# A change to a kernel

A Trainium2 kernel in Tile for eight cores. Each change is traced through the code before it is run; then its result is given, and at the end why.

## The inputs

From the reference program:

~~~python
kernel_name = 'mk_recurrent_d1_jaxref_r8_1aa4d4'
_drawn_inputs = setup_float32
def setup_float32(seed: int=0):
    np.random.seed(seed)
    _w = jnp.asarray
    def _L0_attn_setup():
        import jax, jax.numpy as jnp
        import numpy as np
        DIM = 128
        DIM_HEADS = 128
        HEADS = 8
        DHEAD = DIM_HEADS // HEADS
        EPS = 1e-06
        def _l2norm(t, axis=-1):
            n = jnp.sqrt(jnp.sum(t * t, axis=axis, keepdims=True))
            return t / jnp.maximum(n, 1e-12)
        key = jax.random.key(0)
        k1, k2, k3 = jax.random.split(key, 3)
        x = jax.random.normal(k1, (8, 512, DIM), dtype=jnp.float32)
        norm_weight = jnp.ones((DIM,), dtype=jnp.float32)
        w_qkv = jax.random.normal(k2, (3 * DIM_HEADS, DIM), dtype=jnp.float32) * (1.0 / np.sqrt(DIM))
        temperature = jnp.zeros((HEADS, 1, 1), dtype=jnp.float32)
        w_out = jax.random.normal(k3, (DIM, DIM_HEADS), dtype=jnp.float32) * (1.0 / np.sqrt(DIM_HEADS))
        return {'x': x, 'norm_weight': norm_weight, 'w_qkv': w_qkv, 'temperature': temperature, 'w_out': w_out}
    _L0_attn_in = _L0_attn_setup()
    def _L0_ffn_setup():
        import jax, jax.numpy as jnp
        import numpy as np
        B, S, D, E, F = (2, 256, 128, 8, 512)
        key = jax.random.key(0)
        ks = jax.random.split(key, 4)
        return {'hidden_states': jax.random.normal(ks[0], (B, S, D), dtype=jnp.float32), 'Wr': jax.random.normal(ks[1], (D, E), dtype=jnp.float32) * (1.0 / np.sqrt(D)), 'W1': jax.random.normal(ks[2], (E, D, F), dtype=jnp.float32) * (1.0 / np.sqrt(D)), 'b1': jnp.zeros((E, F), dtype=jnp.float32), 'W2': jax.random.normal(ks[3], (E, F, D), dtype=jnp.float32) * (1.0 / np.sqrt(F)), 'b2': jnp.zeros((E, D), dtype=jnp.float32)}
    _L0_ffn_in = _L0_ffn_setup()
    _d = {'L0_attn_x': _L0_attn_in['x'], 'L0_attn_norm_weight': _L0_attn_in['norm_weight'], 'L0_attn_w_qkv': _L0_attn_in['w_qkv'], 'L0_attn_temperature': _L0_attn_in['temperature'], 'L0_attn_w_out': _L0_attn_in['w_out'], 'L0_ffn_Wr': _L0_ffn_in['Wr'], 'L0_ffn_W1': _L0_ffn_in['W1'], 'L0_ffn_b1': _L0_ffn_in['b1'], 'L0_ffn_W2': _L0_ffn_in['W2'], 'L0_ffn_b2': _L0_ffn_in['b2']}
    _x0 = _d['L0_attn_x']
    _d['L0_attn_x'] = jax.random.normal(jax.random.fold_in(jax.random.key(0), 1), (2, 1024, 128), dtype=_x0.dtype)
    del _x0
    return _d
def setup_float32(seed=0):
    import zlib
    import numpy as np
    out = dict(_drawn_inputs(seed))
    spreads = {'L0_attn_norm_weight': (1.0, 0.6),
     'L0_attn_temperature': (0.0, 2.0),
     'L0_ffn_b1': (0.0, 0.8),
     'L0_ffn_b2': (0.0, 0.8)}
    factors = {}
    for name, (base, spread) in spreads.items():
        noise = np.random.default_rng([zlib.crc32(name.encode()), seed]).standard_normal(out[name].shape)
        drawn = base * np.exp(spread * noise) if base else spread * noise
        out[name] = jnp.asarray(drawn.astype(out[name].dtype))
    for name, factor in factors.items():
        out[name] = (out[name] * factor).astype(out[name].dtype)
    return out
def setup_inputs():
    return {k: jnp.asarray(v).astype(jnp.bfloat16) for k, v in setup_float32(0).items()}
~~~

## The kernel

This version passes the check below.

~~~python
from contextlib import ExitStack
import numpy as np
from concourse import bass, mybir
from concourse.libnrt import get_dma_mask_from_physical, logical_to_physical_core_id, PhysicalAddress
F32 = mybir.dt.float32
F16 = mybir.dt.float16
BF = mybir.dt.bfloat16
I32 = mybir.dt.int32
ACT = mybir.ActivationFunctionType
ALU = mybir.AluOpType
AX = mybir.AxisListType
ENG = mybir.EngineType
NE, FF, D, C = 8, 512, 128, 64
NS = NE * C
ROUNDS = 256 // C
FULL = int(np.float32(C).view(np.int32))
def input_shard_spec():
    return {"L0_attn_x": ("core_a", ("core_b", "hbm"), None)}
def kernel(tc, ins, outs):
    nc = tc.nc
    x, out = ins["L0_attn_x"], outs[0]
    wr, w1, w2 = ins["L0_ffn_Wr"], ins["L0_ffn_W1"], ins["L0_ffn_W2"]
    b1, b2 = ins["L0_ffn_b1"], ins["L0_ffn_b2"]
    wqkv, wout = ins["L0_attn_w_qkv"], ins["L0_attn_w_out"]
    nw, temp = ins["L0_attn_norm_weight"], ins["L0_attn_temperature"]
    V, S, G, T = nc.vector, nc.scalar, nc.gpsimd, nc.tensor
    with (
        tc.sbuf_pool(name="wk", bufs=1) as wk,
        tc.psum_pool(name="ps", bufs=8) as psp,
        tc.manual_schedule(engines={ENG.PE, ENG.Activation, ENG.DVE, ENG.Pool, ENG.SP}),
    ):
        def mm(o, l, r, **k):
            k.setdefault("start", True)
            k.setdefault("stop", True)
            T.matmul(o, lhsT=l, rhs=r, **k)
        def core(arm):
            first = arm.logical - arm.logical % 8
            return arm.logical % 8, lambda q: logical_to_physical_core_id(first + q, arm.node_id_4, trn_type="TRN2")
        def psum(shape, dt, name):
            return psp.tile(shape, dt, name=name, tag="ps")
        def sb(shape, dt, name):
            return wk.tile(shape, dt, name=name)
        x_sb = sb([128, 2, D], BF, "x_sb")
        wr_sb = sb([128, NE], BF, "wr_sb")
        wq_sb = sb([128, 3, D], BF, "wq_sb")
        wo_sb = sb([128, D], BF, "wo_sb")
        b1w = sb([128, FF], BF, "b1w")
        b2r = sb([128, D], BF, "b2r")
        nw_sb = sb([128, 1], BF, "nw_sb")
        tp_sb = sb([128, 1], BF, "tp_sb")
        w1_sb = [sb([128, 2, FF], BF, f"w1_{k}") for k in range(4)]
        w2_sb = [sb([128, 2, 4, D], BF, f"w2_{k}") for k in range(4)]
        def w1_load(k):
            nc.sync.dma_start(out=w1_sb[k][:], in_=w1[2 * k:2 * k + 2].rearrange("e d f -> d e f"))
        def w2_load(k, h=None):
            if h is None:
                nc.sync.dma_start(out=w2_sb[k][:], in_=w2[2 * k:2 * k + 2].rearrange("e (p c) d -> p e c d", c=4))
            else:
                c = slice(2 * h, 2 * h + 2)
                nc.sync.dma_start(out=w2_sb[k][:, :, c], in_=w2[2 * k:2 * k + 2].rearrange("e (p c) d -> p e c d", c=4)[:, :, c])
        nc.sync.dma_start(out=x_sb[:], in_=x.rearrange("o (p j) d -> p (o j) d", j=2))
        nc.sync.dma_start(out=wr_sb[:], in_=wr[:, :])
        nc.sync.dma_start(out=wq_sb[:], in_=wqkv.rearrange("(p t) c -> p t c", t=3))
        w1_load(0)
        w1_load(1)
        nc.sync.dma_start(out=b1w[64:72, :], in_=b1[:, :])
        nc.sync.dma_start(out=b1w[96:104, :], in_=b1[:, :])
        w1_load(2)
        w1_load(3)
        NP = 34
        gall = sb([128, 4, NP], F32, "gall")
        every = sb([128, 8, 2 * D], BF, "every")
        ident = sb([128, 128], BF, "ident")
        ones = sb([128, 128], BF, "ones")
        nones = sb([128, 128], BF, "nones")
        cm = sb([128, 128], BF, "cm")
        tri = sb([128, 128], BF, "tri")
        one = sb([1, 1], F32, "one")
        ee = sb([128, 1], F32, "ee")
        ev = sb([128, 2], F32, "ev")
        base = sb([1, 2, NE], BF, "base")
        G.iota(base[:], pattern=[[0, 2], [-256, NE]], base=2048, channel_multiplier=0, allow_small_or_imprecise_dtypes=True)
        V.memset(one[:], 1.0)
        V.memset(ident[:], 1.0)
        G.affine_select(out=ident[:], in_=ident[:], compare_op=ALU.is_equal, fill=0.0, base=0,
                        pattern=[[-1, 128]], channel_multiplier=1)
        G.dma_start(out=nw_sb[:], in_=nw.rearrange("(p o) -> p o", o=1))
        tv = temp[:, :, 0]
        G.dma_start(out=tp_sb[:], in_=bass.AP(tensor=tv.tensor, offset=tv.offset, ap=[[1, 8], [0, 16], [1, 1]]))
        for g in range(2):
            G.dma_start(out=b1w[32 * g:32 * g + 8, :], in_=b1[:, :])
        V.memset(ones[:], 1.0)
        V.memset(ee[:], 2.718281828459045)
        V.memset(ev[:], -0.5)
        V.memset(every[:, 1:8, :], 0.0)
        far = sb([128, NP], F32, "far")
        V.memset(far[:], 0.0)
        warm = sb([1, 1], F32, "warm")
        S.activation(warm[:], one[:], ACT.Gelu)
        for t, f in ((cm, 1.0 / 128.0), (tri, -1.0), (nones, -1.0), (b2r, 0.0)):
            S.mul(t[:], ones[:], f)
        nc.sync.dma_start(out=b2r[0:NE, :], in_=b2[:, :])
        w2_load(0)
        def w2_part(r, h):
            nc.sync.dma_start(out=w2_sb[1][r, h], in_=w2[2 + h].rearrange("(p c) d -> p c d", c=4)[r])
        w2_part(slice(0, 64), 0)
        eb = sb([128, 8, 1], BF, "eb")
        V.reduce_max(eb[:, :, 0], ident[:].rearrange("p (g r) -> p r g", g=4)[:, 0:8, :], axis=AX.X)
        own = sb([128, 2, 1], F32, "own")
        V.reduce_sum(own[:, :, 0], ident[:].rearrange("p (a b j) -> p b a j", b=2, j=16), axis=AX.XY)
        V.tensor_scalar(far[:, 0:32].rearrange("p (b j) -> p b j", b=2), own[:].broadcast_to([128, 2, 16]), 1e14, -1e14,
                        ALU.mult, ALU.add)
        exchanges = ExitStack()
        cc = exchanges.enter_context(tc.collective(replica_groups=[list(range(8))], shared_outs=[gall[:, 0:3, :], every[:]], sems=3))
        st = sb([128, 2, 6], F32, "st")
        mv = sb([128, 2, 2], F32, "mv")
        var = mv[:, :, 1]
        pp = psum([128, 2, NE], F32, "p_p")
        pxT = psum([128, 256], F32, "p_xT")
        pw = psum([128, NE], F32, "p_w")
        mm(pp[:], ones[0:1, :], base[:], stop=False)
        pk = psum([128, 512], F32, "p_keep")
        def keep(n):
            mm(pk[:, 0:n], ones[:], ones[:, 0:1].broadcast_to([128, n]))
        for n in (512, 512, 256, 128):
            keep(n)
        for j in range(2):
            mm(pxT[:, j * 128:(j + 1) * 128], x_sb[:, j, :], ident[:])
            V.bn_stats(st[:, j, :], x_sb[:, j, :])
        keep(256)
        mm(pw[:], cm[:], wr_sb[:])
        keep(256)
        keep(256)
        xT = sb([128, 256], BF, "xT")
        S.copy(xT[:], pxT[:])
        nxc = sb([128, 2, D], BF, "nxc")
        xr = sb([128, 2, D], BF, "xr")
        for j in range(2):
            V.bn_aggr(mv[:, j, :], st[:, j, :])
            S.activation(nxc[:, j, :], x_sb[:, j, :], ACT.Identity, bias=mv[:, j, 0:1], scale=-1.0)
        nwf = sb([128, 1], F32, "nwf")
        S.copy(nwf[:], nw_sb[:])
        vv = sb([128, 2, 2], F32, "vv")
        V.tensor_scalar(vv[:, 1, :], var, 1.0 + 1e-6, 1e-11, ALU.mult, ALU.add)
        wrc = sb([128, 2, NE], BF, "wrc")
        wrf = sb([128, NE], F32, "wrf")
        V.tensor_tensor(wrc[:, 0, :], wr_sb[:], pw[:], ALU.subtract)
        V.tensor_tensor(wrf[:], wr_sb[:], pw[:], ALU.subtract)
        r2 = sb([128, 2], F32, "r2")
        V.reciprocal(r2[:], vv[:, 1, :])
        V.tensor_tensor(wrc[:, 1, :], wrf[:], wrc[:, 0, :], ALU.subtract)
        rs = sb([128, 2, 2], F32, "rs")
        G.tensor_scalar(vv[:, 0, :], var, 1e-5, None, ALU.add)
        G.affine_select(out=tri[:], in_=tri[:], compare_op=ALU.is_ge, fill=0.0, base=-1,
                        pattern=[[1, 128]], channel_multiplier=-1)
        G.tensor_tensor(rs[:, 0, :], vv[:, 0, :], ev[:], ALU.pow)
        ion = sb([128, NE, C], F16, "ion")
        G.iota(ion[:], pattern=[[-256, NE], [-1, C]], base=2048, channel_multiplier=0, allow_small_or_imprecise_dtypes=True)
        tpf = sb([128, 1], F32, "tpf")
        G.tensor_copy(tpf[:], tp_sb[:])
        et = sb([128, 1], F32, "et")
        G.tensor_tensor(et[:], ee[:], tpf[:], ALU.pow)
        bm = sb([128, 4, 32], BF, "bm")
        G.memset(bm[:], 0.0)
        for g in range(4):
            G.memset(bm[32 * g:32 * g + 32, g, :], 1.0)
        G.tensor_tensor(rs[:, 1, :], vv[:, 1, :], ev[:], ALU.pow)
        pwT = psum([128, 3, D], F32, "p_wT")
        for t in range(3):
            mm(pwT[:, t, :], wq_sb[:, t, :], ident[:])
        pl = psum([128, 2, NE], F32, "p_l")
        for j in range(2):
            for i in range(2):
                mm(pl[:, j, :], xT[:, j * 128:(j + 1) * 128], wrc[:, i, :], start=i == 0, stop=i == 1)
        mx = sb([128, 2, 1], F32, "mx")
        for j in range(2):
            V.tensor_scalar(xr[:, j, :], x_sb[:, j, :], mv[:, j, 0:1], r2[:, j:j + 1], ALU.subtract, ALU.mult)
        V.reduce_max(mx[:, :, 0], pl[:], axis=AX.X)
        pg = psum([128, 128], F32, "p_gram")
        keep(256)
        for j in range(2):
            mm(pg[:], nxc[:, j, :], xr[:, j, :], start=j == 0, stop=j == 1)
            keep((96, 288)[j])
        wT = sb([128, 3 * D], BF, "wT")
        wTv = wT[:].rearrange("c (p t) -> c t p", t=3)
        S.mul(wTv[:, :, 0:86], pwT[:, :, 0:86], nwf[:])
        gram = sb([128, 128], BF, "gram")
        S.mul(gram[:], pg[:], -1.0)
        mask = sb([128, 2, NE], BF, "mask")
        V.tensor_tensor(mask[:], pl[:], mx[:].broadcast_to([128, 2, NE]), ALU.is_equal)
        lc = sb([128, 2, NE], F32, "lc")
        S.copy(lc[:], pl[:])
        mm(pp[:], tri[:], mask[:], start=False, stop=False)
        mm(pp[:, 1, :], nones[:], mask[:, 0, :], start=False)
        pct = psum([128, NE], F32, "p_ct")
        for j in range(2):
            mm(pct[:], ones[:], mask[:, j, :], start=j == 0, stop=j == 1)
        pxc = psum([128, 256], BF, "p_xcT")
        for j in range(2):
            T.transpose(pxc[:, j * 128:(j + 1) * 128], nxc[:, j, :], ident[:])
        ptk = psum([128, 128], F32, "p_tk")
        mm(ptk[:], gram[:], wT[:, D:2 * D])
        ptqk = psum([128, 2 * D], F32, "p_tqk")
        mm(ptqk[:], gram[:], wT[:, 0:2 * D])
        xcT = sb([128, 256], BF, "xcT")
        S.mul(xcT[:], pxc[:], -1.0)
        xn = sb([128, 2, D], BF, "xn")
        for j in range(2):
            V.tensor_scalar(xn[:, j, :], nxc[:, j, :], rs[:, 0, j:j + 1], -1.0, ALU.mult, ALU.mult)
        cd = sb([128, 2, NE], F32, "cd")
        code = sb([128, 2], F32, "code")
        for j in range(2):
            V.tensor_tensor_reduce(out=cd[:, j, :], in0=pp[:, j, :], in1=mask[:, j, :], scale=1.0, scalar=0.0,
                                   op0=ALU.mult, op1=ALU.max, accum_out=code[:, j:j + 1])
        flag = sb([1, 1], F32, "flag")
        V.reduce_max(flag[:], pct[0:1, :], axis=AX.X)
        phs = {}
        def banks(phs):
            for q in range(2):
                for g in range(4):
                    h, cp = g // 2, g % 2
                    r = slice(32 * g, 32 * g + 8)
                    mm(phs[h, cp][:, q, :], b1w[r, 2 * cp + q::4], eb[r, 4 * h:4 * h + 4, :].broadcast_to([8, 4, C]), start=q == 0, stop=False)
        for h in range(2):
            for cp in range(2):
                phs[h, cp] = psum([128, 2, 256], F32, f"ph{h}{cp}")
        banks(phs)
        oh = sb([128, 2, NS], BF, "oh")
        ionf = ion[:].rearrange("p e c -> p (e c)")
        def one_hot(h, j):
            s = slice(h * 256, h * 256 + 256)
            V.tensor_scalar(oh[:, j, s], ionf[:, s], code[:, j:j + 1], None, ALU.is_equal)
        t1k = sb([128, 128], BF, "t1k")
        S.copy(t1k[:], ptk[:])
        S.mul(wTv[:, :, 86:128], pwT[:, :, 86:128], nwf[:])
        sq = sb([128, 2, D], BF, "sq")
        one_hot(0, 0)
        V.tensor_tensor(sq[:].rearrange("p t d -> p (t d)"), wT[:, 0:2 * D], ptqk[:], ALU.mult)
        S.copy(w2_sb[1][0:1, 1, 0, 0:1], gram[0:1, 0:1])
        w2_part(slice(0, 128), 1)
        w2_load(2)
        w2_part(slice(64, 128), 0)
        for h in range(2):
            w2_load(3, h)
        nc.sync.dma_start(out=wo_sb[:], in_=wout[:, :])
        one_hot(0, 1)
        one_hot(1, 0)
        def gather(ps, o_, h, js=range(2)):
            for j in js:
                mm(ps[:], xn[:, j, :], o_[:, j, h * 256:(h + 1) * 256], start=j == 0, stop=j == 1)
        pS = psum([128, NP], F32, "p_s")
        for g in range(4):
            r = slice(32 * g, 32 * g + 32)
            mm(pS[r, 0:32], wT[:, r], t1k[:, r])
        psel = [psum([128, 256], F32, f"p_sel{h}") for h in range(2)]
        for t in range(2):
            mm(pS[:, 32 + t:33 + t], sq[:, t, :], ones[:, 0:1])
        gather(psel[0], oh, 0)
        pay = gall[:, 3, :]
        V.tensor_tensor(pay, pS[:], far[:], ALU.add)
        one_hot(1, 1)
        xs = sb([128, NS], BF, "xs")
        S.copy(xs[:, 0:256], psel[0][:])
        ly = sb([128, 2, NE], F32, "ly")
        for j in range(2):
            V.tensor_scalar(ly[:, j, :], lc[:, j, :], mx[:, j, :], rs[:, 0, j:j + 1], ALU.subtract, ALU.mult)
        th = sb([128, 2, NE], F32, "th")
        ht = sb([128, 2, 4, 256], BF, "ht")
        def up(ph, ht_, xs_, h, cp):
            for q in range(2):
                c = 2 * cp + q
                for e in range(4 * h, 4 * h + 4):
                    s = slice((e - 4 * h) * C, (e - 4 * h) * C + C)
                    mm(ph[:, q, s], w1_sb[e // 2][:, e % 2, c::4], xs_[:, e * C:e * C + C], start=False,
                       stop=q == 1 and e % 4 == 3)
            S.activation(ht_[:, h, 2 * cp:2 * cp + 2, :], ph[:], ACT.Gelu)
        gather(psel[1], oh, 1)
        S.copy(xs[:, 256:512], psel[1][:])
        pv = psum([128, 256], F32, "p_v")
        mm(pv[:], wT[:, 2 * D:3 * D], xcT[:])
        vT = sb([128, 256], BF, "vT")
        S.activation(th[:], ly[:], ACT.Tanh, scale=0.5)
        V.tensor_copy(vT[:], pv[:])
        dn = sb([128, 2, NE], F32, "dn")
        up(phs[0, 0], ht, xs, 0, 0)
        up(phs[0, 1], ht, xs, 0, 1)
        for arm in tc.SwitchCoreId([ENG.Pool], n=128):
            r, phys = core(arm)
            def near(d):
                return phys(r // 4 * 4 + (r + d) % 4)
            for d in range(1, 4):
                pa = PhysicalAddress.from_phys(near(d), node_id=arm.node_id_4)
                cc.remote_dma(gall[:, d - 1, :], pay, remote_sem=cc.sems[0], pid=pa.pnc, routing_id=pa.rid,
                              dma_engine_mask=get_dma_mask_from_physical(near(0), near(d)))
            n = sum(bin(get_dma_mask_from_physical(near(-d), near(0))).count("1") for d in range(1, 4))
            cc.wait_inc(cc.sems[0], n, acquire=[gall[:, 0:3, :]])
        accd = sb([128, 2, D], BF, "accd")
        G.memset(accd[:], 0.0)
        def transposed(po_, o_, q):
            for k in range(2):
                for j in range(2):
                    T.transpose(po_[:, k, j, :], o_[:, j, (2 * q + k) * 128:(2 * q + k + 1) * 128], ident[:])
        oht = sb([128, 4, 2, 128], BF, "oht")
        woT = sb([128, D], BF, "woT")
        poh = psum([128, 4, 2, 128], BF, "p_oh")
        for q in range(2):
            transposed(poh[:, 2 * q:2 * q + 2], oh, q)
        for cp in range(2):
            up(phs[1, cp], ht, xs, 1, cp)
        val = nc.values_load(flag[0:1, 0:1].bitcast(I32), min_val=0,
                             max_val=2**31 - 1, skip_runtime_bounds_check_because="only compared with zero")
        ex = sb([128, 2, NE], F32, "ex")
        pm = sb([128, 2], F32, "pm")
        cf = sb([128, 2], F32, "cf")
        gs = sb([128, NP], F32, "gs")
        n2 = sb([128, 2], F32, "n2")
        rn = sb([128, 2], F32, "rn")
        V.reduce_sum(gs[:, 32:34], gall[:, :, 32:34].rearrange("p r f -> p f r"), axis=AX.X)
        V.tensor_scalar(n2[:], gs[:, 32:34], 1e-24, None, ALU.max)
        G.tensor_tensor(rn[:], n2[:], ev[:], ALU.pow)
        V.reduce_sum(gs[:, 0:32], gall[:, :, 0:32].rearrange("p r f -> p f r"), axis=AX.X)
        V.tensor_scalar(dn[:], th[:], -1.0, 1.0, ALU.mult, ALU.add)
        V.tensor_scalar(gs[:, 0:32], gs[:, 0:32], et[:], 0.5, ALU.mult, ALU.mult)
        V.reciprocal(dn[:], dn[:])
        rk = sb([128, 32], F32, "rk")
        V.transpose(rk[:], rn[:, 1:2].broadcast_to([128, 32]))
        V.scalar_tensor_tensor(ex[:], th[:], 1.0, dn[:], ALU.add, ALU.mult)
        sim = sb([128, 32], F32, "sim")
        smx = sb([128, 1], F32, "smx")
        V.tensor_tensor_reduce(out=sim[:], in0=gs[:, 0:32], in1=rk[:], scale=rn[:, 0:1], scalar=-3e38, op0=ALU.mult,
                               op1=ALU.max, accum_out=smx[:])
        tt = sb([128, 32], F32, "tt")
        y = sb([128, 4, D], BF, "y")
        def down(po, ht_, k, cs=range(-1, 4)):
            for c in cs:
                for h in range(2):
                    s = (2 * k + h) % 4 * C
                    if c < 0:
                        mm(po[h * 64:h * 64 + 64, :], eb[:, 2 * k + h, :].broadcast_to([128, C]), b2r[:], stop=False)
                    else:
                        mm(po[h * 64:h * 64 + 64, :], ht_[:, k // 2, c, s:s + C], w2_sb[k][:, h, c, :], start=False, stop=c == 3)
        po = []
        for k in range(3):
            po.append(psum([128, D], F32, f"po{k}"))
            down(po[k], ht, k)
        acc = [psum([128, D], F32, f"acc{j}") for j in range(2)]
        po.append(psum([128, D], F32, "po3"))
        down(po[3], ht, 3, range(-1, 2))
        def add(k):
            for j in range(2):
                mm(acc[j][:], oht[:, k, j, :], y[:, k, :], start=k == 0, stop=k == 3)
        V.tensor_copy(oht[:, 0:2], poh[:, 0:2])
        V.tensor_copy(oht[:, 3], poh[:, 3])
        S.activation(tt[:], sim[:], ACT.Tanh, bias=smx[:], scale=-1.0)
        S.copy(y[:, 0, :], po[0][:])
        S.copy(oht[:, 2], poh[:, 2])
        S.copy(y[:, 1, :], po[1][:])
        S.copy(y[:, 2, :], po[2][:])
        down(po[3], ht, 3, range(2, 4))
        pwo = psum([128, D], BF, "p_wo")
        T.transpose(pwo[:], wo_sb[:], ident[:])
        S.copy(y[:, 3, :], po[3][:])
        for k in range(4):
            add(k)
        dd = sb([128, 32], F32, "dd")
        V.tensor_scalar(dd[:], tt[:], 1.0, None, ALU.add)
        V.reduce_sum(pm[:], ex[:], axis=AX.X)
        V.reciprocal(dd[:], dd[:])
        V.reciprocal(pm[:], pm[:])
        hp = sb([128, 2], F32, "hp")
        ex2 = sb([128, 32], F32, "ex2")
        sm = sb([128, 1], F32, "sm")
        V.scalar_tensor_tensor(ex2[:], tt[:], -1.0, dd[:], ALU.add, ALU.mult, accum_out=sm[:])
        V.tensor_scalar(hp[:], pm[:], 0.5, None, ALU.mult)
        V.reciprocal(sm[:], sm[:])
        at = sb([128, 4, 32], BF, "at")
        V.tensor_tensor(at[:], ex2[:].rearrange("p (a j) -> p a j", a=1).broadcast_to([128, 4, 32]), bm[:], ALU.mult)
        V.tensor_scalar(woT[:], pwo[:], sm[:], None, ALU.mult)
        V.tensor_tensor(cf[:], hp[:], rs[:, 1, :], ALU.mult)
        p1 = psum([128, 128], F32, "p_t1")
        mm(p1[:], at[:].rearrange("p a j -> p (a j)"), woT[:])
        t1 = sb([128, 128], BF, "t1")
        V.tensor_copy(t1[:], p1[:])
        p3 = [psum([128, D], F32, f"p_so{j}") for j in range(2)]
        for j in range(2):
            mm(p3[j][:], vT[:, j * 128:(j + 1) * 128], t1[:])
        def finish(acc, p3, tz, g, o):
            for j in range(2):
                S.activation(tz[:, j, :], acc[j][:], ACT.Tanh, scale=hp[:, j:j + 1])
            for j in range(2):
                V.scalar_tensor_tensor(tz[:, j, :], tz[:, j, :], 1.0, acc[j][:], ALU.add, ALU.mult)
            for j in range(2):
                V.scalar_tensor_tensor(g[:, j, :], p3[j][:], cf[:, j:j + 1], tz[:, j, :], ALU.mult, ALU.mult)
            for j in range(2):
                V.tensor_add(o[:, j, :], g[:, j, :], x_sb[:, j, :])
        def results(n):
            return (sb([128, 2, D], F32, f"tz{n}"), sb([128, 2, D], BF, f"g{n}"),
                    sb([128, 2, D], BF, f"o{n}"))
        res = results("")
        finish(acc, p3, *res)
        code_r = sb([128, 2], F32, "code_r")
        oh_r = sb([128, 2, NS], BF, "oh_r")
        xs_r = sb([128, NS], BF, "xs_r")
        ht_r = sb([128, 2, 4, 256], BF, "ht_r")
        oht_r = sb([128, 4, 2, 128], BF, "oht_r")
        y_r = sb([128, 4, D], BF, "y_r")
        with tc.If(val > FULL):
            V.tensor_copy(code_r[:], code[:])
            with tc.For_i(1, ROUNDS, 1):
                V.tensor_scalar(code_r[:], code_r[:], float(C), None, ALU.add)
                for j in range(2):
                    V.tensor_scalar(oh_r[:, j, :], ionf[:], code_r[:, j:j + 1], None, ALU.is_equal)
                for h in range(2):
                    pg = psum([128, 256], F32, f"p_g{h}_r")
                    gather(pg, oh_r, h)
                    V.tensor_copy(xs_r[:, h * 256:h * 256 + 256], pg[:])
                phr = {(h, cp): psum([128, 2, 256], F32, f"ph{h}{cp}_r") for h in range(2) for cp in range(2)}
                banks(phr)
                for h in range(2):
                    for cp in range(2):
                        up(phr[h, cp], ht_r, xs_r, h, cp)
                for q in range(2):
                    pr = psum([128, 2, 2, 128], BF, f"p_oh{q}_r")
                    transposed(pr, oh_r, q)
                    V.tensor_copy(oht_r[:, 2 * q:2 * q + 2], pr[:])
                for k in range(4):
                    pr = psum([128, D], F32, f"po{k}_r")
                    down(pr, ht_r, k)
                    S.copy(y_r[:, k, :], pr[:])
                for j in range(2):
                    pr = psum([128, D], F32, f"acc{j}_i")
                    for k in range(4):
                        mm(pr[:], oht_r[:, k, j, :], y_r[:, k, :], start=k == 0, stop=k == 3)
                    V.tensor_add(accd[:, j, :], accd[:, j, :], pr[:])
            acc_r = [psum([128, D], F32, f"acc{j}_r") for j in range(2)]
            p3_r = [psum([128, D], F32, f"p_so{j}_r") for j in range(2)]
            for j in range(2):
                mm(acc_r[j][:], ident[:], accd[:, j, :], stop=False)
                for k in range(4):
                    mm(acc_r[j][:], oht[:, k, j, :], y[:, k, :], start=False, stop=k == 3)
                mm(p3_r[j][:], vT[:, j * 128:(j + 1) * 128], t1[:])
            finish(acc_r, p3_r, *res)
        ov = out.rearrange("b t d -> (b t d)").rearrange("(r p f) -> p r f", r=8, p=128)
        def send(o):
            of = o[:].rearrange("p j d -> p (j d)")
            nc.sync.dma_start(out=ov[:, 0, :], in_=of)
            for arm in tc.SwitchCoreId([ENG.Pool], n=128):
                r, phys = core(arm)
                if r:
                    pa = PhysicalAddress.from_phys(phys(0), node_id=arm.node_id_4)
                    cc.remote_dma(every[:, r, :], of, remote_sem=cc.sems[1 + r // 4], pid=pa.pnc, routing_id=pa.rid,
                                  dma_engine_mask=get_dma_mask_from_physical(phys(r), phys(0)))
                else:
                    for half in range(2):
                        n = sum(bin(get_dma_mask_from_physical(phys(q), phys(0))).count("1")
                                for q in range(max(1, half * 4), half * 4 + 4))
                        cc.wait_inc(cc.sems[1 + half], n, acquire=[every[:, half * 4:half * 4 + 4, :]])
        send(res[2])
        exchanges.close()
        nc.sync.dma_start(out=ov[:, 1:4, :], in_=every[:, 1:4, :])
        nc.sync.dma_start(out=ov[:, 4:8, :], in_=every[:, 4:8, :])
~~~

## The check

Each version is built for the chip and then run in the instruction-level simulator with its race detector on. The run must end, and the outputs must be finite and agree with the reference within bounds. A version can fail by a data race, a semaphore race, a deadlock, NaN or inf, wrong values, a read of memory that it has not written, or a refusal by the build. The simulator fills memory that was never written with NaN and refuses most reads of bytes that still belong to an earlier tile. Tile gives a tile its slot at its first write; tiles of one tag take their slots in the order in which the code first writes them, while other ready work may be reordered; a deadlock over slots is found when the kernel is built. The race detector takes semaphore waits and drains, with what follows from them, as order. Queue order serves between TensorE's matmuls and transposes, except in the row-tile case below; on another engine it does not order a compute instruction's write after an earlier compute instruction's read, whatever the distance. It also counts as data races, when nothing orders them, two engines on one PSUM bank and 32-partition quadrant, reads included; two matmuls from different row tiles of one tiling mode into one bank and quadrant; and two Pool instructions in which different Q7 cores both read or both write the same 16 partitions, the cores being counted from each operand's start partition. A wait on an engine's compute instruction covers its earlier compute instructions. Most reads of SBUF or PSUM bytes last written under another tensor's name are refused, padding included.

## Change 1, to the kernel above

~~~diff
--- before.py
+++ after.py
@@ -266,13 +266,16 @@
             V.tensor_scalar(ly[:, j, :], lc[:, j, :], mx[:, j, :], rs[:, 0, j:j + 1], ALU.subtract, ALU.mult)
         th = sb([128, 2, NE], F32, "th")
         ht = sb([128, 2, 4, 256], BF, "ht")
-        def up(ph, ht_, xs_, h, cp):
+        def up(ph, ht_, xs_, h, cp, act=True):
             for q in range(2):
                 c = 2 * cp + q
                 for e in range(4 * h, 4 * h + 4):
                     s = slice((e - 4 * h) * C, (e - 4 * h) * C + C)
                     mm(ph[:, q, s], w1_sb[e // 2][:, e % 2, c::4], xs_[:, e * C:e * C + C], start=False,
                        stop=q == 1 and e % 4 == 3)
+            if act:
+                gelu(ph, ht_, h, cp)
+        def gelu(ph, ht_, h, cp):
             S.activation(ht_[:, h, 2 * cp:2 * cp + 2, :], ph[:], ACT.Gelu)
         gather(psel[1], oh, 1)
         S.copy(xs[:, 256:512], psel[1][:])
@@ -280,7 +283,6 @@
         mm(pv[:], wT[:, 2 * D:3 * D], xcT[:])
         vT = sb([128, 256], BF, "vT")
         S.activation(th[:], ly[:], ACT.Tanh, scale=0.5)
-        V.tensor_copy(vT[:], pv[:])
         dn = sb([128, 2, NE], F32, "dn")
         up(phs[0, 0], ht, xs, 0, 0)
         up(phs[0, 1], ht, xs, 0, 1)
@@ -305,8 +307,8 @@
         poh = psum([128, 4, 2, 128], BF, "p_oh")
         for q in range(2):
             transposed(poh[:, 2 * q:2 * q + 2], oh, q)
-        for cp in range(2):
-            up(phs[1, cp], ht, xs, 1, cp)
+        up(phs[1, 0], ht, xs, 1, 0)
+        up(phs[1, 1], ht, xs, 1, 1, act=False)
         val = nc.values_load(flag[0:1, 0:1].bitcast(I32), min_val=0,
                              max_val=2**31 - 1, skip_runtime_bounds_check_because="only compared with zero")
         ex = sb([128, 2, NE], F32, "ex")
@@ -318,6 +320,7 @@
         V.reduce_sum(gs[:, 32:34], gall[:, :, 32:34].rearrange("p r f -> p f r"), axis=AX.X)
         V.tensor_scalar(n2[:], gs[:, 32:34], 1e-24, None, ALU.max)
         G.tensor_tensor(rn[:], n2[:], ev[:], ALU.pow)
+        G.tensor_copy(oht[:], poh[:])
         V.reduce_sum(gs[:, 0:32], gall[:, :, 0:32].rearrange("p r f -> p f r"), axis=AX.X)
         V.tensor_scalar(dn[:], th[:], -1.0, 1.0, ALU.mult, ALU.add)
         V.tensor_scalar(gs[:, 0:32], gs[:, 0:32], et[:], 0.5, ALU.mult, ALU.mult)
@@ -330,6 +333,9 @@
         V.tensor_tensor_reduce(out=sim[:], in0=gs[:, 0:32], in1=rk[:], scale=rn[:, 0:1], scalar=-3e38, op0=ALU.mult,
                                op1=ALU.max, accum_out=smx[:])
         tt = sb([128, 32], F32, "tt")
+        S.activation(tt[:], sim[:], ACT.Tanh, bias=smx[:], scale=-1.0)
+        gelu(phs[1, 1], ht, 1, 1)
+        V.tensor_copy(vT[:], pv[:])
         y = sb([128, 4, D], BF, "y")
         def down(po, ht_, k, cs=range(-1, 4)):
             for c in cs:
@@ -346,22 +352,22 @@
         acc = [psum([128, D], F32, f"acc{j}") for j in range(2)]
         po.append(psum([128, D], F32, "po3"))
         down(po[3], ht, 3, range(-1, 2))
-        def add(k):
-            for j in range(2):
-                mm(acc[j][:], oht[:, k, j, :], y[:, k, :], start=k == 0, stop=k == 3)
-        V.tensor_copy(oht[:, 0:2], poh[:, 0:2])
-        V.tensor_copy(oht[:, 3], poh[:, 3])
-        S.activation(tt[:], sim[:], ACT.Tanh, bias=smx[:], scale=-1.0)
+        def add(k, j):
+            mm(acc[j][:], oht[:, k, j, :], y[:, k, :], start=k == 0, stop=k == 3)
         S.copy(y[:, 0, :], po[0][:])
-        S.copy(oht[:, 2], poh[:, 2])
         S.copy(y[:, 1, :], po[1][:])
         S.copy(y[:, 2, :], po[2][:])
         down(po[3], ht, 3, range(2, 4))
         pwo = psum([128, D], BF, "p_wo")
         T.transpose(pwo[:], wo_sb[:], ident[:])
         S.copy(y[:, 3, :], po[3][:])
-        for k in range(4):
-            add(k)
+        add(0, 0)
+        add(1, 0)
+        add(2, 0)
+        add(0, 1)
+        add(3, 0)
+        for k in range(1, 4):
+            add(k, 1)
         dd = sb([128, 32], F32, "dd")
         V.tensor_scalar(dd[:], tt[:], 1.0, None, ALU.add)
         V.reduce_sum(pm[:], ex[:], axis=AX.X)
~~~

### Trace

1. Hunks in order.
   - `up` gains `act=True`, and its activation moves into a new helper `gelu(ph, ht_, h, cp)`, which reads a `ph` bank and writes two `c` planes of `ht_`.
   - `V.tensor_copy(vT[:], pv[:])` leaves its place after the `th` activation. It touches `pv` (PSUM, tag "ps") and `vT` (SBUF).
   - `up(phs[1, 1], ..., act=False)` issues matmuls only.
   - `G.tensor_copy(oht[:], poh[:])` is new on Pool, between the `rn` pow and the later `et`/`rk` work. It replaces two Vector copies and one Scalar copy.
   - `tt`'s tanh, `gelu(phs[1, 1], ht, 1, 1)` and the `vT` copy now stand after `sim`.
   - `add` takes `(k, j)`, and the eight accumulating matmuls are reordered.

2. `up`/`gelu`. For `up(phs[0, 0], ht, xs, 0, 0)` the default `act=True` calls `gelu(ph, ht_, h, cp)`, whose line is `S.activation(ht_[:, h, 2 * cp:2 * cp + 2, :], ph[:], ACT.Gelu)`. The slices are the old ones: planes 0:2 for cp=0 and 2:4 for cp=1. `gelu` is defined in the enclosing function before the first call of `up`, so the name resolves. In the `If` body `up(phr[h, cp], ht_r, xs_r, h, cp)` passes five arguments and keeps its activation.

3. `phs[1, 1]`. Does anything read `ht[:, 1, 2:4]` before it is written? Its readers are `down(po[2], ...)` and `down(po[3], ...)` with `k // 2 == 1` and c in 2..3. The new `gelu(phs[1, 1], ht, 1, 1)` stands in the code before `def down` and its calls. Writer precedes reader in trace order, so Tile makes the semaphore for it.
   - For k=2, c=2 the operand is `ht[:, 1, 2, 0:64]`, in the range that gelu writes.
   - For k=3, c=3 it is `ht[:, 1, 3, 192:256]`, also covered.

4. Could the later release of `phs[1, 1]` and `pv` close a cycle over the 8 slots? First writes after the hidden-layer banks run `pS`, `psel0`, `psel1`, `pv`, `poh`, `po0`, `po1`, `po2`, `po3`, `pwo`, `acc0`, `acc1`, `p_t1`, `p_so0`, `p_so1`.
   - When `poh` is written, `ph10`, `ph11` and `pv` are live, with `ph00` and `ph01` at most besides: six with `poh`. `pS`, `psel0` and `psel1` are released by the `pay` add and the two `xs` copies, all earlier.
   - `gelu(1,1)` waits on its matmuls, and on Scalar queue order behind `tt`. `tt` waits on `sim`, which rests on `gall`, `rn`, `rk`, `et` and `th`. None of those needs a PE instruction later than `gather(psel[1], oh, 1)`.
   - With `ph11`, `pv` and `poh` held, five slots serve `po0` to `po3` and one more. `po2` needs `ht[1, 2:4]`, which needs that gelu and no later slot. `pwo` and `acc0` then follow the release of `ph11`, `pv` and `poh`.
   No edge runs back from these readers to a later PE write, so the slot chain drains.

5. `vT`. Its readers are `mm(p3[j][:], vT[:, ...], t1[:])` and the one in the `If`, both after the new place of the copy. `pv` was written whole by `mm(pv[:], wT[:, 2 * D:3 * D], xcT[:])`: 256 fp32 are 1 KiB, inside one bank. Vector reads PSUM and writes SBUF, which is legal.

6. `tt`. `S.activation(tt[:], sim[:], ACT.Tanh, bias=smx[:], scale=-1.0)` follows `V.tensor_tensor_reduce(... accum_out=smx[:])`, and `tt` is created one line above it. `dd` and `ex2` read it later. Nothing is left unwritten.

7. The new Pool instruction. `poh = psum([128, 4, 2, 128], BF, "p_oh")` comes from `psp.tile`, a pool made by `tc.psum_pool(name="ps", bufs=8)`. Its size is 1024 bf16, 2048 bytes per partition, one full bank. `oht` is an SBUF tile of the same shape, so shapes and dtypes match.
   - Is Pool allowed this source? `G` is `nc.gpsimd` by `V, S, G, T = nc.vector, nc.scalar, nc.gpsimd, nc.tensor`. This is an explicit engine, not `nc.any`, so no legalisation step may move it to Vector or Scalar.
   - The Trainium skill's PSUM page states that GpSimd has neither a PSUM read port nor a write port, and that a GpSimd op with a PSUM operand fails the compiler back end's verifier.
   - Do other `G` operations in this file touch PSUM? The compute ones work on `base`, `ident`, `mv`, `vv`, `tri`, `rs`, `ev`, `ion`, `tp_sb`, `tpf`, `ee`, `et`, `bm`, `accd`, `n2` and `rn`. All are made by `sb`, so no precedent exists in the file.
   - The instruction is traced unconditionally, outside `tc.If` and every `SwitchCoreId` arm. Every build contains it. The suspicion stands: the operand is illegal.

8. Ordering around that copy, briefly. On Pool it stands after the `rn` pow, which waits for `n2`, and no later Pool line reads `oht`. Its readers are `add` and the `acc_r` matmuls, all traced after it. Had the engine been able to reach PSUM, the written columns would be complete: `transposed` fills `poh[:, 0:2]` and `poh[:, 2:4]`.

9. `add` order. `acc[0]` receives k = 0, 1, 2, 3, with `start` at k=0 and `stop` at k=3. `acc[1]` receives 0, then 1, 2, 3. The two tiles hold separate slots, hence separate banks, so interleaving `add(0, 1)` between `add(2, 0)` and `add(3, 0)` clears no written-bits of the other group. First writes stay in the order `acc0`, `acc1`. Each pair uses `oht[:, k, j, :]` with `y[:, k, :]`, eight distinct pairs, none missing.

10. Weighing. Slots, operand coverage, accumulation groups and moved reads all close. The one fault is `G.tensor_copy(oht[:], poh[:])`, a Pool read of PSUM. It is certain on every schedule and is met while the kernel is built, before any simulation could show a race or a value. The forecast is that the build refuses the kernel.

Verdict before the run: the build refuses it (chance of passing: 2 in 100).

### Result

The version was refused by the build.

~~~text
ValueError: I-907 (InstTensorCopy): ins[0], tensor 'p_oh_865', is in PSUM, which the Pool engine (nc.gpsimd) cannot read or write, and the compiler refuses it. Issue this instruction on nc.vector or nc.scalar, or give it a tensor in SBUF
~~~

## Trying a fix

Step 7 found this fault. The message's `ins[0]`, tensor `p_oh_865`, is `poh[:]` in the added `G.tensor_copy(oht[:], poh[:])`; I-907 is that InstTensorCopy on Pool. The single copy needs an engine that reads PSUM; Vector held part of that work before.

~~~diff
--- before.py
+++ after.py
@@ -321,5 +321,5 @@
         V.tensor_scalar(n2[:], gs[:, 32:34], 1e-24, None, ALU.max)
         G.tensor_tensor(rn[:], n2[:], ev[:], ALU.pow)
-        G.tensor_copy(oht[:], poh[:])
+        V.tensor_copy(oht[:], poh[:])
         V.reduce_sum(gs[:, 0:32], gall[:, :, 0:32].rearrange("p r f -> p f r"), axis=AX.X)
         V.tensor_scalar(dn[:], th[:], -1.0, 1.0, ALU.mult, ALU.add)
~~~

Vector may read PSUM and write SBUF, and the other Pool compute lines use SBUF only. The copy now heads the Vector queue before `sim`, so `tt` and `gelu(phs[1, 1], ht, 1, 1)` follow it. It waits only for the eight transposes into `poh`, which need neither activation. With `ph11`, `pv` and `poh` held, five slots remain for `po0` to `po3` and `pwo`. A hidden race in the moved reads seems unlikely. Chance of passing: 92 in 100.

The patched version passed the check.

The run confirms that the patched version builds and passes; it was not run on a chip. The patch cures the fault: Vector can read PSUM. It gives up the Pool placement and keeps the rest of the change. The forecast's "heads the Vector queue" is false: the `gs[:, 32:34]` sum, which waits for the peers' `gall`, and the `n2` line stand before the copy, so it does not wait "only" for transposes.

## Why change 1 failed

The deciding rule is the one on the Trainium skill's PSUM page, which the refusal repeats: Pool has no port into PSUM, so the operand is illegal whatever the schedule. Before the change two `V.tensor_copy` lines and one `S.copy` moved the same bytes, on engines that can read PSUM. The build stops at the instruction, before any race or value can be examined.

On a chip. The build refuses this version, so no program exists and nothing reaches a chip.

The trace in hindsight. The forecast was right, by the real cause. Step 7 decided it: it bound `G` to `nc.gpsimd`, traced `poh` to the PSUM pool, and found no branch around the line. Recounted: 4 x 2 x 128 bf16 are 1024 elements, 2048 bytes, one bank; step 4's six live slots and its five remaining slots hold; step 9's eight `add` pairs are complete. One clause of step 4 is too strict: `pwo` is the "one more" tile of the five slots, so it need not follow the release of `ph11`, `pv` and `poh` to get a slot. The conclusion that the chain drains does not change.

The refusal confirms step 7 alone. The slot chain of step 4, the moved `gelu` and `vT` of steps 3 and 5, and the reordered `add` of step 9 were not run in the refused version. The patched version keeps those lines, with `poh` still one tile and first written at the same place, and passes with them together; none was tested alone.

To carry over. When a change moves a PSUM evacuation copy to another engine, look up which pool made the source tile and whether that engine can read PSUM: a `nc.gpsimd` instruction with a PSUM operand is refused at build, while `nc.vector` and `nc.scalar` can take it.
